# A change to a kernel

A Trainium2 kernel in raw Bass. Each change is traced through the code before it is run; then its result is given, and at the end why.

## The inputs

The reference program's inputs, by name, type and shape:

~~~text
x: float32 [8, 256, 512]
cond_2048: float32 [8, 512]
L0_cond_Wq: float32 [256, 256]
L0_cond_Wk: float32 [256, 256]
L0_cond_Wv: float32 [256, 256]
L0_cond_b: float32 [1]
L0_ffn_gate_W_packed: int32 [4096, 256]
L0_ffn_gate_scales: float32 [4096, 16]
L0_ffn_up_W_packed: int32 [4096, 256]
L0_ffn_up_scales: float32 [4096, 16]
L0_ffn_down_W_packed: int32 [512, 2048]
L0_ffn_down_scales: float32 [512, 128]
~~~

## The kernel

This version passes the check below. Parts that the changes do not touch are left out, as marked.

~~~python
from contextlib import ExitStack
import concourse.bass as bass
import numpy as np
from concourse import mybir
P = 128
B, C, T = 8, 256, 512
F = 4096
NHEAD, DH = 16, 16
CK = C // P
TT = T // P
BLOCK = 32
QUADS = NHEAD // 4
UNIT_HEADS = P // DH
HALF = 64
SLOTS = NHEAD // 2
SEED_ROW = 48
MAX_ROW = 51
STACK_ROWS = 53
SEED_Q = 1024.0
MASK_K = 32768.0
MAX_K = 16.0
SCORE_SCALE = DH ** -0.5
Y_SCALE = 64.0
W_SCALE = 64.0
I_SCALE = 64.0
CODE_SCALE = 2.0 ** 6
UNITS = F // P
GROUP = 4
CHUNKS = B * C // 512
STEPS = CHUNKS * UNITS
RING = 2 * GROUP
IN_RING = GROUP + 1
AHEAD_UNITS = 3
LAST_CHUNK = (CHUNKS - 1) * UNITS
LAST_SHARED = LAST_CHUNK // GROUP - 1
SOLO = 2
WORDS = 2 * P + 2 * P + 256
DQ_STEPS = 3
STACK_DMAS = 10
MAX_DMAS = 4
def build(nc, x, mask, bias, wq, wk, wv, packed, scales, out):
    f32, f16, f8, u32 = mybir.dt.float32, mybir.dt.float16, mybir.dt.float8e4, mybir.dt.uint32
    ALU, ACT, AX = mybir.AluOpType, mybir.ActivationFunctionType, mybir.AxisListType
    ctx = ExitStack()
    with ctx:
        def sb(name, shape, dt):
            return ctx.enter_context(nc.sbuf_tensor(name, shape, dt))
        def ps(name, shape, dt):
            return ctx.enter_context(nc.psum_tensor(name, shape, dt))
        def sem(name):
            return ctx.enter_context(nc.semaphore(name))
        y_hi = sb("y_hi", [P, TT, 4 * C], f16)
        y_lo = sb("y_lo", [P, TT, 4 * C], f16)
        w_ring = sb("w_ring", [P, RING, 2, 2, WORDS], f16)
        dq_nibbles = sb("dq_nibbles", [P, 2, 2, WORDS // 4], u32)
        dq_scales = sb("dq_scales", [P, 2, WORDS], f32)
        dq_size = sb("dq_size", [P, 2, WORDS // 4], u32)
        dq_code = sb("dq_code", [P, 2, WORDS // 4], u32)
        dq_w = sb("dq_w", [P, 2, WORDS], f32)
        w_dram = nc.dram_tensor("w_parts", [UNITS, P, 2, 2, WORDS], f16, kind="Internal").ap()
        big = sb("big", [P, 8192], f32)
        p_exp = big[:, :].rearrange("p (k e i q) -> p k e i q", k=TT, e=2, i=2)
        acc = sb("acc", [P, 4, T], f32)
        stack = NHEAD * T
        wide = sb("wide", [P, 3 * stack], f16)
        q_stack = wide[:, 0:stack].rearrange("p (b s q) -> p b s q", b=2, q=T)
        k_stack = wide[:, stack:2 * stack].rearrange("p (b s q) -> p b s q", b=2, q=T)
        v_words = TT * NHEAD * 32
        v_rows = wide[:, 2 * stack:2 * stack + 2 * v_words].bitcast(f32).rearrange(
            "p (k h d) -> p k h d", k=TT, h=NHEAD)
        parts = wide[:, 2 * stack + 2 * v_words:].rearrange("p (u n q) -> p u n q", u=2, q=T)
        qk = [[[parts[:, u, 2 * s + i, :] for i in range(2)] for u in range(2)] for s in range(2)]
        small = sb("small", [P, 2560], f32)
        x_in = small[:, 0:1024].rearrange("p (k t) -> p k t", k=CK)
        w_parts = [[small[:, 1024 + i * 512:1024 + (i + 1) * 512].bitcast(f16).rearrange(
            "p (e k o) -> p e k o", e=2, k=CK)[:, e] for e in range(2)] for i in range(3)]
        gelu = sb("gelu", [P, 2, T], f32)
        inter = sb("inter", [P, T], f32)
        av_sb = sb("av_sb", [P, T], f32)
        y_f = sb("y_f", [P, TT, 64], f32)
        y_rec = sb("y_rec", [P, TT, 4], f32)
        maxima = sb("maxima", [P, 2, 16], f32)
        max_rows = [sb("max_hi", [16, P], f16), sb("max_lo", [16, P], f16)]
        ident = sb("ident", [P, P], f32)
        any_key = sb("any_key", [P, B], f32)
        act_warm = sb("act_warm", [1, 1], f32)
        any_now = sb("any_now", [P, 1], f32)
        in_hi = sb("in_hi", [P, IN_RING, T], f16)
        in_lo = sb("in_lo", [P, IN_RING, T], f16)
        x_parts = [sb("x_hi", [P, 2, T], f16), sb("x_lo", [P, 2, T], f16)]
        w_proj = [big[:, 6400 + i * 512:6400 + (i + 1) * 512].rearrange("p (k o) -> p k o", k=CK) for i in range(3)]
        mask_all = big[:, 0:T]
        mask_b = big[0:B, 4096:4608]
        mask_s = big[0:B, 4608:5120]
        any_b = big[0:B, 5120:5121]
        bias_b = big[0:B, 5121:5122]
        bias_s = big[0:B, 5122:5123]
        bias_hi = big[0:B, 5124:5125].bitcast(f16)[:, 0:1]
        bias_lo = big[0:B, 5125:5126]
        seed = big[0:B, 5632:5632 + 768].bitcast(f16).rearrange("b (r t) -> b r t", r=3)
        any_dram = nc.dram_tensor("any_keys", [B, 1], f32, kind="Internal").ap()
        seed_dram = nc.dram_tensor("seed_rows", [B, 3, T], f16, kind="Internal").ap()
        qk_dram = nc.dram_tensor("qk_parts", [2, 4, DH, UNIT_HEADS, T], f16, kind="Internal").ap()
        psum = ps("psum", [P, 8, 512], f32)
        p_av, p_misc = psum[:, 6, :], psum[:, 7, :]
        def gate_bank(u):
            return psum[:, 0 if u > LAST_CHUNK and u % 2 else 2, :]
        def up_bank(u):
            return psum[:, 1 if u > LAST_CHUNK and u % 2 else 3, :]
        def score_bank(b, i):
            return 2 * i if b < SOLO else 0
        def out_bank(j, r):
            return psum[:, 2 + r % 2 if j < LAST_SHARED else 4 + r, :]
        proj_in = [sem(f"proj_in{i}") for i in range(3)]
        ident_in = sem("ident_in")
# ... lines 116 to 121 left out
        dve_own = sem("dve_own")
        act_own = sem("act_own")
        warm_in = sem("warm_in")
        any_set = sem("any_set")
        seed_out = sem("seed_out")
        x_loaded = sem("x_loaded")
        x_hi_s = sem("x_hi_s")
        x_lo_s = sem("x_lo_s")
        wp_hi_s = sem("wp_hi_s")
        wp_lo_s = sem("wp_lo_s")
        qk_proj = sem("qk_proj")
        qk_hi = sem("qk_hi")
        qk_lo = sem("qk_lo")
        v_proj = sem("v_proj")
        v_ready = sem("v_ready")
        qk_out = [sem("qk_out0"), sem("qk_out1")]
        stack_in = [sem("stack_in0"), sem("stack_in1")]
        max_mm = sem("max_mm")
        max_red = sem("max_red")
        max_t = sem("max_t")
        max_hi_s = sem("max_hi_s")
        max_lo_s = sem("max_lo_s")
        max_in = sem("max_in")
        score_mm = sem("score_mm")
        exp_done = sem("exp_done")
        av_done = sem("av_done")
        av_out = sem("av_out")
        y_t = sem("y_t")
        y_rec_s = sem("y_rec_s")
        y_norm = sem("y_norm")
        y_hi_s = sem("y_hi_s")
        y_lo_s = sem("y_lo_s")
# ... lines 154 to 171 left out
        pool_spare = nc.gpsimd.alloc_register("pool_spare")
        block = ctx.enter_context(nc.Block())
        AHEAD = 10
        PLAN = (
# ... lines 176 to 184 left out
        SHARED_PLAN = (
# ... lines 186 to 194 left out
        WORK = ("Q0", "K0", "Q1", "K1", "V0", "V1")
        def plan(g, first, last, shared):
            tile = AHEAD + sum(steps.split().count("m") for steps in PLAN[:g])
            for step in (SHARED_PLAN if shared else PLAN)[g].split():
                if step in ("A2", "A3", "AO", "Y", "YN") and first and g == 0:
                    continue
                if step in ("MT", "MH", "ML", "MV") and last and g == QUADS - 1:
                    continue
                if step[0] in "dhl" and (step[1] == "0") != first:
                    continue
                if step == "L2" and not first or step == "L3" and first:
                    continue
                if last and (step in ("X", "XH", "F0", "G1") or step[0:2] in WORK and step[0:2] != "V1"):
                    continue
                if step == "m":
                    quad, at = 1 + tile // 16, tile % 16
                    tile += 1
                    if not (last and quad >= QUADS):
                        yield step, (quad, at)
                else:
                    yield step, None
        def of_batch(b, g):
            return (b, g) if g < 4 else (b + 1, g - 4)
        def of_side(side, g):
            return side if g < 4 else 1 - side
        def head_of(g, e, i):
            return 8 * (g // 2) + 4 * e + 2 * (g % 2) + i
        def attention():
            for b in range(B):
                yield b, 0, "any", None
                for g in range(QUADS):
                    for step, arg in plan(g, b == 0, b == B - 1, b >= SOLO):
                        yield b, g, step, arg
            for step in "| A2 | A3 | AO | | Y | YN | |".split():
                yield B, 0, step, None
        def ffn(c):
            for u in range(UNITS * c, UNITS * (c + 1)):
                for step in ("G0", "G1", "G2", "G3", "U0", "U1", "U2", "U3"):
                    yield u, step, None
                if u >= GROUP and u % GROUP == 0:
                    for r in range(4):
                        for i in range(GROUP):
                            yield u, "D", (u // GROUP - 1, r, i)
            if c == CHUNKS - 1:
                for step in ("G0", "G1"):
                    yield STEPS, step, None
                for i in range(GROUP):
                    for r in range(4):
                        yield STEPS, "D", (STEPS // GROUP - 1, r, i)
        def schedule():
            steps = list(attention())
            ready = []
            for n, (b, g, step, _) in enumerate(steps):
                if step == "YN" and g == 0 and b >= SOLO and b % 2 == 0:
                    places = [m for m in range(n, len(steps)) if steps[m][2] == "|"]
                    ready.append(places[1] + 1)
            for b, g, step, arg in steps[:ready[0]]:
                yield "attention", b, g, step, arg
            for c in range(CHUNKS):
                rest = list(ffn(c))
                span = steps[ready[c]:ready[c + 1]] if c < CHUNKS - 1 else []
                left = sum(step == "|" for _, _, step, _ in span)
                for b, g, step, arg in span:
                    yield "attention", b, g, step, arg
                    if step == "|":
                        count = len(rest) // left
                        left -= 1
                        for u, name, part in rest[:count]:
                            yield "ffn", u, None, name, part
                        rest = rest[count:]
                for u, name, part in rest:
                    yield "ffn", u, None, name, part
        def wait_from(eng, sem, value):
            if not isinstance(value, int) or value > 0:
                eng.wait_ge(sem, value)
        def wait_apart(eng, spare, sem, value):
            eng.wait_ge(sem, value)
            eng.reg_mov(spare, 0)
        def group_free(eng, n):
            wait_from(eng, sum_mm, 4 * (n // GROUP - 1))
        def pair(value):
            return float(np.array([value, value], np.float16).view(np.float32)[0])
        def load_x(sp, b):
            sp.dma_start(x_in, x[b].rearrange("(k p) t -> p k t", p=P)).then_inc(x_loaded, 16)
        def load_unit(sp, n):
            wait_from(sp, w_f_s, n - 1)
            sp.dma_start(dq_nibbles[:, n % 2, 1], packed[n]).then_inc(dq_in[n % 2], 16)
            sp.dma_start(dq_scales[:, n % 2],
                         scales[n].unsqueeze(1).broadcast_to([8, 16, WORDS])).then_inc(dq_in[n % 2], 16)
        def spill_unit(sp, n):
            sp.wait_ge(w_lo_s, n + 1)
            sp.dma_start(w_dram[n], w_ring[:, n % RING]).then_inc(w_out[n % RING], 16)
        def reload_unit(sp, n):
            group_free(sp, n)
            if n < UNITS + RING:
                sp.wait_ge(w_out[n % RING], 16 * (UNITS // RING))
            sp.dma_start(w_ring[:, n % RING], w_dram[n % UNITS]).then_inc(w_in[n % RING], 16)
        def store_rows(sp, c):
            for r in range(4):
                sp.wait_ge(acc_add, 4 * ((c + 1) * UNITS // GROUP - 1) + r + 1)
                sp.dma_start(out[(4 * c + r) * P:(4 * c + r + 1) * P, :], acc[:, r, :]).then_inc(stored, 16)
        def load_rows(sp, c):
            wait_from(sp, stored, 64 * c)
            sp.dma_start(acc[:, :, :], x.rearrange("b (k p) t -> p (b k) t", p=P)[:, 4 * c:4 * c + 4, :]).then_inc(acc_in, 16)
        def store_qk(sp, b, u, side):
            sp.wait_ge(qk_lo, 4 * b + 2 * u + side + 1)
            for n in (2 * side, 2 * side + 1):
                sp.dma_start(qk_dram[u, n].rearrange("r h q -> h r q"), parts[:, u, n]).then_inc(qk_out[u], 16)
        def fill_half(eng, b, side, u, e):
            slots = slice(4 * u, 4 * u + 4)
            r, heads = HALF * e, slice(4 * e, 4 * e + 4)
            eng.dma_start(q_stack[r:r + 32, side, slots, :],
                          qk_dram[u, 0:1, :, heads].broadcast_to([2, DH, 4, T])).then_inc(stack_in[u], 16)
            eng.dma_start(q_stack[r + 32:r + 48, side, slots, :], qk_dram[u, 1, :, heads]).then_inc(stack_in[u], 16)
            eng.dma_start(k_stack[r:r + 32, side, slots, :], qk_dram[u, 2:4, :, heads]).then_inc(stack_in[u], 16)
            eng.dma_start(k_stack[r + 32:r + 48, side, slots, :], qk_dram[u, 2, :, heads]).then_inc(stack_in[u], 16)
            eng.dma_start(k_stack[r + SEED_ROW:r + SEED_ROW + 3, side, slots, :],
                          seed_dram[b].unsqueeze(1).broadcast_to([3, 4, T])).then_inc(stack_in[u], 16)
        def fill_stack(sp, b, side, u, again):
            sp.wait_ge(qk_out[u], 64 * b + 64)
            if again:
                sp.wait_ge(score_mm, 32 * (b - 2) + 16 * u + 16)
            for e in range(2):
                fill_half(sp, b, side, u, e)
        def move_max(sp, b, side, g):
            sp.wait_ge(max_lo_s, 4 * b + g + 1)
            for e in range(2):
                for i in range(2):
                    r = HALF * e + MAX_ROW + i
                    sp.dma_start(q_stack[r:r + 1, side, 2 * g:2 * g + 2, :].rearrange(
                        "o h (t q) -> o (h t) q", q=P), max_rows[i][8 * e:8 * e + 8, :]).then_inc(max_in, 16)
        def weight_f(pool, n):
            pool.wait_ge(dq_step, DQ_STEPS * n + DQ_STEPS)
            wait_from(pool, w_lo_s, n)
            nc.gpsimd.tensor_tensor(dq_w[:, :, :], dq_code[:, :, :].bitcast(f8),
                                    dq_scales[:, n % 2].unsqueeze(1).broadcast_to([P, 2, WORDS]),
                                    ALU.mult).then_inc(w_f_s, 1)
        def weight_hi(act, n):
            if n >= RING:
                group_free(act, n)
                act.wait_ge(w_out[n % RING], 16 * (n // RING))
            act.wait_ge(w_f_s, n + 1)
            nc.scalar.activation(w_ring[:, n % RING, 0], dq_w[:, :, :], ACT.Copy,
                                 scale=CODE_SCALE * W_SCALE).then_inc(w_hi_s, 1)
        def weight_lo(dve, n):
            dve.wait_ge(w_hi_s, n + 1)
            nc.vector.scalar_tensor_tensor(out=w_ring[:, n % RING, 1], in0=dq_w[:, :, :], scalar=CODE_SCALE * W_SCALE,
                                           in1=w_ring[:, n % RING, 0], op0=ALU.mult,
                                           op1=ALU.subtract).then_inc(w_lo_s, 1)
        def decode(dve, n, k):
            done, nibbles = DQ_STEPS * n, dq_nibbles[:, n % 2]
            if k == 0:
                dve.wait_ge(dq_in[n % 2], 32 * (n // 2) + 32)
                nc.vector.tensor_scalar(nibbles[:, 0], nibbles[:, 1], 4, None,
                                        ALU.logical_shift_left).then_inc(dq_step, 1)
            elif k == 1:
                dve.wait_ge(dq_step, done + 1)
                nc.vector.tensor_scalar(dq_size[:, :, :], nibbles, 2, 0x1C1C1C1C, ALU.logical_shift_right,
                                        ALU.bitwise_and).then_inc(dq_step, 1)
            else:
                dve.wait_ge(dq_step, done + 2)
                wait_from(dve, w_f_s, n)
                nc.vector.scalar_tensor_tensor(out=dq_code[:, :, :], in0=nibbles, scalar=0x80808080, in1=dq_size[:, :, :],
                                               op0=ALU.bitwise_and, op1=ALU.bitwise_or).then_inc(dq_step, 1)
# ... lines 359 to 415 left out
        def _(pool):
            for e in range(2):
                nc.gpsimd.memset(k_stack[HALF * e + 32:HALF * e + 64].bitcast(f32), pair(MAX_K)).then_inc(fixed, 1)
                pool.wait_ge(fixed, e + 1)
            nc.gpsimd.memset(v_rows[:, :, :, :], 0.0).then_inc(fixed, 1)
            pool.wait_ge(fixed, 3)
            nc.gpsimd.memset(v_rows[:, :, :, DH:DH + 1], 1.0 / Y_SCALE).then_inc(fixed, 1)
            pool.wait_ge(fixed, 4)
            nc.gpsimd.memset(ident[:, :], 0.0).then_inc(ident_in, 1)
            pool.wait_ge(ident_in, 1)
            nc.gpsimd.affine_select(out=ident[:, :], in_=ident[:, :], compare_op=ALU.not_equal, fill=1.0, base=0,
                                    pattern=[[-1, P]], channel_multiplier=1).then_inc(ident_in, 1)
            def split_y(b, g):
                q = 4 * b + g
                hi, lo = (y[:, :, b % 4 * C + g // 2 * P:b % 4 * C + g // 2 * P + P].rearrange(
                    "p t (e l c) -> p t e l c", e=2, l=2)[:, :, :, g % 2, :] for y in (y_hi, y_lo))
                f = y_f[:, :, :].rearrange("p t (e c) -> p t e c", e=2)
                if b >= 4:
                    pool.wait_ge(up_mm, UNITS * (b // 2 - 1))
                wait_apart(pool, pool_spare, y_norm, q + 1)
                nc.gpsimd.tensor_copy(hi, f).then_inc(y_hi_s, 1)
                wait_apart(pool, pool_spare, y_hi_s, q + 1)
                nc.gpsimd.tensor_tensor(lo, f, hi, ALU.subtract).then_inc(y_lo_s, 1)
            def x_low(b):
                pool.wait_ge(x_hi_s, b + 1)
                nc.gpsimd.tensor_tensor(x_parts[1][:, :, :], x_in, x_parts[0][:, :, :],
                                        ALU.subtract).then_inc(x_lo_s, 1)
            x_low(0)
            def inter_low(u):
                wait_apart(pool, pool_spare, in_hi_s, u + 1)
                nc.gpsimd.tensor_tensor(in_lo[:, u % IN_RING, :], inter[:, :], in_hi[:, u % IN_RING, :],
                                        ALU.subtract).then_inc(in_lo_s, 1)
            for kind, b, g, step, arg in schedule():
                if kind == "ffn":
                    u = b
                    if step == "G1" and u:
                        inter_low(u - 1)
                    elif step == "U0" and u + AHEAD_UNITS < UNITS:
                        weight_f(pool, u + AHEAD_UNITS)
                elif step == "YN":
                    split_y(*((b, g - 1) if g else (b - 1, 3)))
                elif step == "XH":
                    x_low(b + 1)
                elif step in ("d02", "d12", "d22") and b < SOLO:
                    weight_f(pool, int(step[1]))
        @block.scalar
        def _(act):
            def qk_part(b, side, u, first, bank):
                n = 4 * b + 2 * u + side
                if not first:
                    act.wait_ge(qk_out[u], 64 * b)
                    if side == 0 and u == 0:
                        act.wait_ge(any_set, b + 1)
                act.wait_ge(qk_proj, n + 1)
                scale = (1.0 if first else 1.0 / W_SCALE) if side else any_now[:, :]
                nc.scalar.activation(qk[side][u][0], bank, ACT.Copy, scale=scale).then_inc(qk_hi, 1)
            def v_part(b, u, first, scale):
                act.wait_ge(v_proj, 2 * b + u + 1)
                if not first:
                    act.wait_ge(av_done, 16 * (b - 1) + 8 * u + 8)
                nc.scalar.activation(v_rows[:, :, u * UNIT_HEADS:(u + 1) * UNIT_HEADS, 0:DH],
                                     p_misc.rearrange("p (k h d) -> p k h d", k=TT, h=UNIT_HEADS),
                                     ACT.Copy, scale=scale).then_inc(v_ready, 1)
            def x_high(b):
                act.wait_ge(x_loaded, 16 * b + 16)
                wait_from(act, v_proj, 2 * b)
                nc.scalar.copy(x_parts[0][:, :, :], x_in).then_inc(x_hi_s, 1)
            def max_part(b, g, first):
                q = 4 * b + g
                act.wait_ge(max_t, q + 1)
                if not (first and g == 0):
                    act.wait_ge(max_in, 16 * MAX_DMAS * q)
                nc.scalar.activation(max_rows[0][:, :], p_misc[0:16, 0:P], ACT.Copy,
                                     scale=-1.0 / MAX_K).then_inc(max_hi_s, 1)
            act.dma_start(mask_all, mask[0].partition_broadcast(P)).then_inc(mask_in, 16)
            act.dma_start(mask_b, mask).then_inc(seed_in, 16)
            act.dma_start(bias_b, bias.partition_broadcast(B)).then_inc(seed_in, 16)
# ... lines 493 to 495 left out
            for side in range(2):
                qk_part(0, side, 0, True, psum[:, side, :])
            store_qk(act, 0, 0, 1)
            for side in range(2):
                qk_part(0, side, 1, True, psum[:, 2 + side, :])
            for i in range(3):
                act.wait_ge(proj_in[i], 16)
                nc.scalar.activation(w_parts[i][0], w_proj[i], ACT.Copy, scale=W_SCALE).then_inc(wp_hi_s, 1)
            act.wait_ge(seed_out, 16)
            act.wait_ge(qk_out[0], 64)
# ... lines 506 to 510 left out
            def copy_av(q):
                act.wait_ge(av_done, 4 * q + 4)
                wait_from(act, y_t, q)
                nc.scalar.copy(av_sb[:, :], p_av).then_inc(av_out, 1)
            def gelu_part(u):
                act.wait_ge(gate_mm, u + 1)
                wait_from(act, inter_s, u - 1)
                nc.scalar.activation(gelu[:, u % 2, :], gate_bank(u), ACT.Gelu_apprx_tanh,
                                     scale=1.0 / (Y_SCALE * W_SCALE)).then_inc(gelu_s, 1)
            def inter_high(u):
                act.wait_ge(inter_s, u + 1)
                if u >= IN_RING:
                    act.wait_ge(sum_mm, 4 * ((u - IN_RING) // GROUP + 1))
                nc.scalar.copy(in_hi[:, u % IN_RING, :], inter[:, :]).then_inc(in_hi_s, 1)
            for kind, b, g, step, arg in schedule():
                if kind == "ffn":
                    u = b
                    if step == "G0" and u:
                        inter_high(u - 1)
                    elif step == "G1" and AHEAD_UNITS <= u + AHEAD_UNITS - 1 < UNITS:
                        weight_hi(act, u + AHEAD_UNITS - 1)
                    elif step == "G3":
                        gelu_part(u)
                    continue
                q, first = 4 * b + g, b == 0
                if step[0] == "S":
                    k, i = int(step[1]), int(step[2])
                    act.wait_ge(score_mm, 8 * q + 2 * k + i + 1)
                    wait_from(act, av_done, 4 * q - 3 + k)
                    bank = score_bank(b, i)
                    nc.scalar.activation(p_exp[:, k, :, i], psum[:, bank:bank + 2, :], ACT.Exp,
                                         scale=SCORE_SCALE).then_inc(exp_done, 1)
                elif step == "AO":
                    copy_av(q - 1)
                elif step == "MH":
                    max_part(*of_batch(b, g + 1), False)
                elif step == "MV":
                    nb, ng = of_batch(b, g + 1)
                    move_max(act, nb, of_side(b % 2, g + 1), ng)
                elif step[0:2] in WORK and step[2] == "h":
                    u = int(step[1])
                    if step[0] == "V":
                        v_part(b + 1 - u, u, first and u == 1, 1.0 / W_SCALE)
                    else:
                        qk_part(b + 1, "QK".index(step[0]), u, False, p_misc)
                elif step == "XH":
                    x_high(b + 1)
                elif step in ("h0", "h1", "h2") and b < SOLO:
                    weight_hi(act, int(step[1]))
        @block.vector
        def _(dve):
            nc.vector.memset(act_warm[:, :], 0.0).then_inc(warm_in, 1)
            for e in range(2):
                nc.vector.memset(q_stack[HALF * e + 32:HALF * e + 64].bitcast(f32), pair(SEED_Q)).then_inc(setup, 1)
            dve.wait_ge(mask_in, 16)
            nc.vector.reduce_max(any_now[:, :], mask_all, AX.X).then_inc(any_set, 1)
            dve.wait_ge(seed_in, 32)
            nc.vector.reduce_max(any_b, mask_b, AX.X).then_inc(dve_own, 1)
            nc.vector.tensor_scalar(mask_s, mask_b, 1.0, MASK_K, ALU.subtract, ALU.mult).then_inc(dve_own, 1)
            nc.vector.tensor_scalar(bias_s, bias_b, 1.0 / (SCORE_SCALE * SEED_Q), None, ALU.mult).then_inc(dve_own, 1)
            dve.wait_ge(dve_own, 3)
            nc.vector.tensor_scalar(seed[:, 0, :], mask_s, any_b, None, ALU.mult).then_inc(dve_own, 1)
            nc.vector.tensor_scalar(bias_s, bias_s, any_b, None, ALU.mult).then_inc(dve_own, 1)
            dve.wait_ge(dve_own, 5)
            nc.vector.tensor_copy(bias_hi, bias_s).then_inc(dve_own, 1)
            dve.wait_ge(dve_own, 6)
            nc.vector.tensor_tensor(bias_lo, bias_s, bias_hi, ALU.subtract).then_inc(dve_own, 1)
            nc.vector.tensor_scalar(mask_s, mask_b, 0.0, None, ALU.mult).then_inc(dve_own, 1)
            dve.wait_ge(dve_own, 8)
            nc.vector.tensor_scalar(seed[:, 1, :], mask_s, bias_hi, None, ALU.add).then_inc(setup, 1)
            nc.vector.tensor_scalar(seed[:, 2, :], mask_s, bias_lo, None, ALU.add).then_inc(setup, 1)
            def qk_part(b, side, u, bank, first):
                n = 4 * b + 2 * u + side
                dve.wait_ge(qk_hi, n + 1)
                scale = (1.0 if first else 1.0 / W_SCALE) if side else any_now[:, :]
                nc.vector.scalar_tensor_tensor(out=qk[side][u][1], in0=bank, scalar=scale, in1=qk[side][u][0],
                                               op0=ALU.mult, op1=ALU.subtract).then_inc(qk_lo, 1)
            def reduce_maximum(b, g, n):
                q = 4 * b + g
                if n == 0:
                    wait_from(dve, max_t, q - 1)
                dve.wait_ge(max_mm, 16 * q + n + 1)
                column = 8 * (n % 2) + n // 2
                nc.vector.reduce_max(maxima[:, g % 2, column:column + 1], psum[:, 4 + n % 2, :], AX.X).then_inc(max_red, 1)
            def reduce_pair(b, g, n, bank):
                q = 4 * b + g
                if n == 0:
                    wait_from(dve, max_t, q - 1)
                dve.wait_ge(max_mm, 16 * q + n + 2)
                nc.vector.reduce_max(maxima[:, g % 2, n // 2:n // 2 + 9:8], psum[:, bank:bank + 2, :],
                                     AX.X).then_inc(max_red, 2)
            def max_part(b, g):
                q = 4 * b + g
                dve.wait_ge(max_hi_s, q + 1)
                nc.vector.scalar_tensor_tensor(out=max_rows[1][:, :], in0=p_misc[0:16, 0:P], scalar=-1.0 / MAX_K,
                                               in1=max_rows[0][:, :], op0=ALU.mult,
                                               op1=ALU.subtract).then_inc(max_lo_s, 1)
            def normalise(q):
                dve.wait_ge(y_t, q + 1)
                nc.vector.reciprocal(y_rec[:, :, :], y_rows[:, :, :, DH]).then_inc(y_rec_s, 1)
                dve.wait_ge(y_rec_s, q + 1)
                wait_from(dve, y_lo_s, q)
                nc.vector.tensor_tensor(y_f[:, :, :].rearrange("p k (h d) -> p k h d", h=4), y_rows[:, :, :, 0:DH],
                                        y_rec[:, :, :].unsqueeze(3).broadcast_to([P, TT, 4, DH]),
                                        ALU.mult).then_inc(y_norm, 1)
            y_rows = p_av.rearrange("p (k h d) -> p k h d", k=TT, h=4)
            for side, u in ((0, 0), (1, 0), (0, 1), (1, 1)):
                qk_part(0, side, u, psum[:, 2 * u + side, :], True)
            for i in range(3):
                dve.wait_ge(wp_hi_s, i + 1)
                nc.vector.scalar_tensor_tensor(out=w_parts[i][1], in0=w_proj[i], scalar=W_SCALE, in1=w_parts[i][0],
                                               op0=ALU.mult, op1=ALU.subtract).then_inc(wp_lo_s, 1)
            for n in range(0, 16, 2):
                reduce_pair(0, 0, n, 4 - n % 4)
# ... lines 625 to 627 left out
            dve.wait_ge(any_in, 16)
            nc.vector.tensor_scalar(any_key[:, :], any_key[:, :], 1.0 / W_SCALE, None, ALU.mult).then_inc(dve_own, 1)
            dve.wait_ge(dve_own, 9)
            def inter_part(u):
                dve.wait_ge(gelu_s, u + 1)
                dve.wait_ge(up_mm, u + 1)
                wait_from(dve, in_lo_s, u)
                nc.vector.scalar_tensor_tensor(out=inter[:, :], in0=up_bank(u),
                                               scalar=I_SCALE / (Y_SCALE * W_SCALE),
                                               in1=gelu[:, u % 2, :], op0=ALU.mult, op1=ALU.mult).then_inc(inter_s, 1)
            def add_rows(j, r):
                dve.wait_ge(sum_mm, 4 * j + r + 1)
                if j % (UNITS // GROUP) == 0:
                    dve.wait_ge(acc_in, 16 * (j // (UNITS // GROUP)) + 16)
                else:
                    dve.wait_ge(acc_add, 4 * (j - 1) + r + 1)
                nc.vector.scalar_tensor_tensor(out=acc[:, r, :], in0=out_bank(j, r), scalar=1.0 / (I_SCALE * W_SCALE),
                                               in1=acc[:, r, :], op0=ALU.mult, op1=ALU.add).then_inc(acc_add, 1)
            for kind, b, g, step, arg in schedule():
                if kind == "ffn":
                    u, n = b, b + AHEAD_UNITS
                    if step[0] == "G" and step[1] in "012" and n < UNITS:
                        decode(dve, n, int(step[1]))
                    elif step == "G3" and AHEAD_UNITS <= n - 1 < UNITS:
                        weight_lo(dve, n - 1)
                    elif step == "U3":
                        inter_part(u)
                    elif step == "D" and arg[2] == GROUP - 1:
                        add_rows(arg[0], arg[1])
                elif step == "any":
                    if b < B - 1:
                        nc.vector.tensor_copy(any_now[:, :], any_key[:, b + 1:b + 2]).then_inc(any_set, 1)
                elif step == "m":
                    if b < SOLO:
                        reduce_maximum(*of_batch(b, arg[0]), arg[1])
                    elif arg[1] % 2:
                        reduce_pair(*of_batch(b, arg[0]), arg[1] - 1, 4)
                elif step == "ML":
                    max_part(*of_batch(b, g + 1))
                elif step == "YN":
                    normalise(4 * b + g - 1)
                elif step[0:2] in WORK and step[2] == "l":
                    qk_part(b + 1, "QK".index(step[0]), int(step[1]), p_misc, False)
                elif step[0] == "d" and b < SOLO:
                    decode(dve, int(step[1]), int(step[2]))
                elif step in ("l0", "l1", "l2") and b < SOLO:
                    weight_lo(dve, int(step[1]))
        @block.tensor
        def _(pe):
            def first_qk(side, u, bank):
                for k in range(CK):
                    last = nc.tensor.matmul(bank, w_proj[side][:, k, u * P:(u + 1) * P], x_in[:, k, :],
                                            start=(k == 0), stop=(k == CK - 1))
                last.then_inc(qk_proj, 1)
            def first_v():
                for t in range(TT):
                    for k in range(CK):
                        last = nc.tensor.matmul(p_misc[:, t * P:(t + 1) * P], x_in[:, k, t * P:(t + 1) * P],
                                                w_proj[2][:, k, 0:P], start=(k == 0), stop=(k == CK - 1))
                last.then_inc(v_proj, 1)
            def project_qk(side, u, k):
                for n, (i, j) in enumerate(((0, 0), (0, 1), (1, 0))):
                    last = nc.tensor.matmul(p_misc, w_parts[side][i][:, k, u * P:(u + 1) * P], x_parts[j][:, k, :],
                                            start=(k == 0 and n == 0), stop=(k == CK - 1 and n == 2))
                if k == CK - 1:
                    last.then_inc(qk_proj, 1)
            def project_v(u, i):
                for t in (2 * i, 2 * i + 1):
                    for k in range(CK):
                        for n, (a, c) in enumerate(((0, 0), (0, 1), (1, 0))):
                            last = nc.tensor.matmul(p_misc[:, t * P:(t + 1) * P], x_parts[a][:, k, t * P:(t + 1) * P],
                                                    w_parts[2][c][:, k, u * P:(u + 1) * P],
                                                    start=(k == 0 and n == 0), stop=(k == CK - 1 and n == 2))
                if i == 1:
                    last.then_inc(v_proj, 1)
            def max_tile(b, side, g, n, bank):
                if n == 0:
                    pe.wait_ge(stack_in[g // 2], 16 * STACK_DMAS * b + 16 * STACK_DMAS)
                e, i, t = n % 2, n // 8, n // 2 % 4
                rows, s = slice(HALF * e, HALF * e + MAX_ROW), 2 * g + i
                nc.tensor.matmul(psum[:, bank + e, :], q_stack[rows, side, s, t * P:(t + 1) * P],
                                 k_stack[rows, side, s, :], start=True, stop=True).then_inc(max_mm, 1)
            def early_tile(g, n):
                if (g, n) == (0, 2):
                    pe.wait_ge(qk_lo, 4)
                if n % 2 == 0:
                    wait_from(pe, max_red, 16 * g + n - 2)
                max_tile(0, 0, g, n, 4 - n // 2 % 2 * 2)
            def lone_tile(b, side, g, n):
                pe.wait_ge(max_red, 16 * (4 * b + g) + n - 1)
                max_tile(b, side, g, n, 4)
            def tile_pair(b, side, g, n):
                pe.wait_ge(max_red, 16 * (4 * b + g) + n)
                max_tile(b, side, g, n, 4)
                max_tile(b, side, g, n + 1, 4)
            def transpose_maxima(b, g):
                pe.wait_ge(max_red, 16 * (4 * b + g) + 16)
                nc.tensor.transpose(p_misc[0:16, 0:P], maxima[:, g % 2, :], ident[:, :]).then_inc(max_t, 1)
            def scores(b, side, g, k, i):
                n = 8 * (4 * b + g) + 2 * k + i
                if k == 0 and i == 0:
                    pe.wait_ge(max_in, 16 * MAX_DMAS * (4 * b + g) + 16 * MAX_DMAS)
                wait_from(pe, exp_done, n - 1 if b < SOLO else n)
                for e in range(2):
                    rows, s = slice(HALF * e, HALF * e + STACK_ROWS), 2 * g + i
                    last = nc.tensor.matmul(psum[:, score_bank(b, i) + e, :], k_stack[rows, side, s, k * P:(k + 1) * P],
                                            q_stack[rows, side, s, :], start=True, stop=True)
                last.then_inc(score_mm, 1)
            def product_v(b, g, k):
                q = 4 * b + g
                pe.wait_ge(exp_done, 8 * q + 2 * k + 2)
                if k == 0:
                    pe.wait_ge(v_ready, 2 * b + g // 2 + 1)
                    wait_from(pe, y_norm, q)
                for e in range(2):
                    for i in range(2):
                        r = 64 * e + 32 * i
                        last = nc.tensor.matmul(p_av[r:r + 32, :], v_rows[:, k, head_of(g, e, i), :],
                                                p_exp[:, k, e, i, :], start=(k == 0), stop=(k == TT - 1))
                last.then_inc(av_done, 1)
            def transpose_y(q):
                pe.wait_ge(av_out, q + 1)
                for t in range(TT):
                    last = nc.tensor.transpose(p_av[:, t * P:(t + 1) * P], av_sb[:, t * P:(t + 1) * P], ident[:, :])
                last.then_inc(y_t, 1)
            pe.wait_ge(x_loaded, 16)
            for u in range(2):
                for side in range(2):
                    pe.wait_ge(proj_in[side], 16)
                    first_qk(side, u, psum[:, 2 * u + side, :])
            pe.wait_ge(proj_in[2], 16)
            first_v()
            for n in range(16):
                early_tile(0, n)
            pe.wait_ge(v_ready, 1)
            pe.wait_ge(ident_in, 2)
            transpose_maxima(0, 0)
            for n in range(AHEAD):
                early_tile(1, n)
            def three_products(dst, u, cols, k):
                w, c = w_ring[:, u % RING], u // UNITS % 2
                cols = slice(cols + k // 2 * P, cols + k // 2 * P + P)
                hi, lo = (y[:, k, 512 * c:512 * c + 512] for y in (y_hi, y_lo))
                nc.tensor.matmul(dst, w[:, 0, k % 2, cols], hi, start=(k == 0), stop=False)
                nc.tensor.matmul(dst, w[:, 0, k % 2, cols], lo, start=False, stop=False)
                return nc.tensor.matmul(dst, w[:, 1, k % 2, cols], hi, start=False, stop=(k == TT - 1))
            def wait_bank(u, used, freed):
                if u > LAST_CHUNK:
                    wait_from(pe, freed, u - 1)
                elif u > GROUP and u % GROUP == 1:
                    pe.wait_ge(acc_add, 4 * (u // GROUP - 1) + used + 3)
                else:
                    wait_from(pe, freed, u)
            def gate(u, k):
                if k == 0:
                    if u % UNITS == 0:
                        pe.wait_ge(y_lo_s, 8 * (u // UNITS) + 8)
                    if u < UNITS:
                        pe.wait_ge(w_lo_s, u + 1)
                    else:
                        pe.wait_ge(w_in[u % RING], 16 * (u // RING - UNITS // RING) + 16)
                    wait_bank(u, 0, gelu_s)
                last = three_products(gate_bank(u), u, 0, k)
                if k == TT - 1:
                    last.then_inc(gate_mm, 1)
            def up(u, k):
                if k == 0:
                    wait_bank(u, 1, inter_s)
                last = three_products(up_bank(u), u, 2 * P, k)
                if k == TT - 1:
                    last.then_inc(up_mm, 1)
            def down(j, r, i):
                u = GROUP * j + i
# ... lines 801 to 816 left out
                if i == GROUP - 1:
                    last.then_inc(sum_mm, 1)
            misc = None
            for kind, b, g, step, arg in schedule():
# ... lines 821 to 863 left out
def by_parity(a, axis):
    shape = a.shape
    a = a.reshape(*shape[:axis], shape[axis] // 256, 128, 2, *shape[axis + 1:])
    return a.swapaxes(axis + 1, axis + 2).reshape(shape)
def kernel(**inputs):
# ... lines 869 to 872 left out
    def ffn_units(gate, up, down):
        r = gate.shape[0] // 2
        g, u = (a.reshape(2, r, F // P, P).transpose(2, 1, 0, 3).reshape(F // P, r, 2 * P) for a in (gate, up))
        d = down.reshape(F // 256, r, 2, 256).transpose(0, 2, 1, 3).reshape(F // P, r, 256)
        return np.ascontiguousarray(np.concatenate([g, u, d], axis=2))
# ... lines 878 to 892 left out
    args = {k: nc.dram_tensor(k, v.shape, mybir.dt.from_np(v.dtype), kind="ExternalInput").ap()
            for k, v in arrays.items()}
    out = nc.dram_tensor("out", (B * C, T), mybir.dt.float32, kind="ExternalOutput").ap()
# ... lines 896 to 900 left out
~~~

## The check

Each version is built for the chip and then run in the instruction-level simulator with its race detector on. The run must end, and the outputs must be finite and agree with the reference within bounds. A version can fail by a data race, a semaphore race, a deadlock, NaN or inf, wrong values, a read of memory that it has not written, or a refusal by the build. The simulator fills memory that was never written with NaN and refuses most reads of bytes that still belong to an earlier tile.

## Change 1, to the kernel above

~~~diff
--- before.py
+++ after.py
@@ -34,6 +34,7 @@
 LAST_CHUNK = (CHUNKS - 1) * UNITS
 LAST_SHARED = LAST_CHUNK // GROUP - 1
 SOLO = 2
+HALVED = 4
 WORDS = 2 * P + 2 * P + 256
 DQ_STEPS = 3
 STACK_DMAS = 10
@@ -60,6 +61,8 @@
         w_dram = nc.dram_tensor("w_parts", [UNITS, P, 2, 2, WORDS], f16, kind="Internal").ap()
         big = sb("big", [P, 8192], f32)
         p_exp = big[:, :].rearrange("p (k e i q) -> p k e i q", k=TT, e=2, i=2)
+        p_new = big[:, 0:2048].rearrange("p (n e q) -> p n e q", n=2, e=2)
+        p_half = big[:, 2048:8192].bitcast(f16).rearrange("p (s c e i q) -> p s c e i q", s=3, c=2, e=2, i=2)
         acc = sb("acc", [P, 4, T], f32)
         stack = NHEAD * T
         wide = sb("wide", [P, 3 * stack], f16)
@@ -68,6 +71,8 @@
         v_words = TT * NHEAD * 32
         v_rows = wide[:, 2 * stack:2 * stack + 2 * v_words].bitcast(f32).rearrange(
             "p (k h d) -> p k h d", k=TT, h=NHEAD)
+        v_half = wide[:, 2 * stack:2 * stack + 2 * v_words].rearrange(
+            "p (k h c d) -> p k h c d", k=TT, h=NHEAD, c=2)
         parts = wide[:, 2 * stack + 2 * v_words:].rearrange("p (u n q) -> p u n q", u=2, q=T)
         qk = [[[parts[:, u, 2 * s + i, :] for i in range(2)] for u in range(2)] for s in range(2)]
         small = sb("small", [P, 2560], f32)
@@ -134,6 +139,11 @@
         qk_lo = sem("qk_lo")
         v_proj = sem("v_proj")
         v_ready = sem("v_ready")
+        v_hi_s = sem("v_hi_s")
+        v_cleared = sem("v_cleared")
+        v_summed = sem("v_summed")
+        p_hi_s = sem("p_hi_s")
+        p_lo_s = sem("p_lo_s")
         qk_out = [sem("qk_out0"), sem("qk_out1")]
         stack_in = [sem("stack_in0"), sem("stack_in1")]
         max_mm = sem("max_mm")
@@ -270,6 +280,10 @@
         def wait_apart(eng, spare, sem, value):
             eng.wait_ge(sem, value)
             eng.reg_mov(spare, 0)
+        def half_slot(b, g, k):
+            return (4 * (4 * (b - HALVED) + g) + k) % 3
+        def v_slice(u):
+            return v_half[:, :, u * UNIT_HEADS:(u + 1) * UNIT_HEADS]
         def group_free(eng, n):
             wait_from(eng, sum_mm, 4 * (n // GROUP - 1))
         def pair(value):
@@ -440,6 +454,16 @@
                 pool.wait_ge(x_hi_s, b + 1)
                 nc.gpsimd.tensor_tensor(x_parts[1][:, :, :], x_in, x_parts[0][:, :, :],
                                         ALU.subtract).then_inc(x_lo_s, 1)
+            def p_high(b, g, k, i):
+                kk = 4 * (4 * b + g) + k
+                pool.wait_ge(av_done, kk - 2)
+                wait_apart(pool, pool_spare, exp_done, 2 * kk + i + 1)
+                nc.gpsimd.tensor_copy(p_half[:, half_slot(b, g, k), 0, :, i], p_new[:, i]).then_inc(p_hi_s, 1)
+            def clear_v(u):
+                wait_apart(pool, pool_spare, av_done, 16 * (HALVED - 1) + 8 * u + 8)
+                nc.gpsimd.memset(v_slice(u)[:, :, :, 0, DH:32], 0.0).then_inc(v_cleared, 1)
+                wait_apart(pool, pool_spare, v_cleared, u + 1)
+                nc.gpsimd.memset(v_slice(u)[:, :, :, 0, DH:DH + 1], 1.0 / Y_SCALE).then_inc(v_summed, 1)
             x_low(0)
             def inter_low(u):
                 wait_apart(pool, pool_spare, in_hi_s, u + 1)
@@ -456,6 +480,10 @@
                     split_y(*((b, g - 1) if g else (b - 1, 3)))
                 elif step == "XH":
                     x_low(b + 1)
+                elif step[0] == "S" and b >= HALVED:
+                    p_high(b, g, int(step[1]), int(step[2]))
+                elif step in ("V0h", "V1h") and b + 1 - int(step[1]) == HALVED:
+                    clear_v(int(step[1]))
                 elif step in ("d02", "d12", "d22") and b < SOLO:
                     weight_f(pool, int(step[1]))
         @block.scalar
@@ -473,6 +501,11 @@
                 act.wait_ge(v_proj, 2 * b + u + 1)
                 if not first:
                     act.wait_ge(av_done, 16 * (b - 1) + 8 * u + 8)
+                if b >= HALVED:
+                    nc.scalar.activation(v_slice(u)[:, :, :, 0, 0:DH],
+                                         p_misc.rearrange("p (k h d) -> p k h d", k=TT, h=UNIT_HEADS),
+                                         ACT.Copy, scale=scale).then_inc(v_hi_s, 1)
+                    return
                 nc.scalar.activation(v_rows[:, :, u * UNIT_HEADS:(u + 1) * UNIT_HEADS, 0:DH],
                                      p_misc.rearrange("p (k h d) -> p k h d", k=TT, h=UNIT_HEADS),
                                      ACT.Copy, scale=scale).then_inc(v_ready, 1)
@@ -538,6 +571,12 @@
                     act.wait_ge(score_mm, 8 * q + 2 * k + i + 1)
                     wait_from(act, av_done, 4 * q - 3 + k)
                     bank = score_bank(b, i)
+                    if b >= HALVED:
+                        n = 8 * (q - 4 * HALVED) + 2 * k + i
+                        wait_from(act, p_lo_s, n - 1)
+                        nc.scalar.activation(p_new[:, i], psum[:, bank:bank + 2, :], ACT.Exp,
+                                             scale=SCORE_SCALE).then_inc(exp_done, 1)
+                        continue
                     nc.scalar.activation(p_exp[:, k, :, i], psum[:, bank:bank + 2, :], ACT.Exp,
                                          scale=SCORE_SCALE).then_inc(exp_done, 1)
                 elif step == "AO":
@@ -643,7 +682,24 @@
                     dve.wait_ge(acc_add, 4 * (j - 1) + r + 1)
                 nc.vector.scalar_tensor_tensor(out=acc[:, r, :], in0=out_bank(j, r), scalar=1.0 / (I_SCALE * W_SCALE),
                                                in1=acc[:, r, :], op0=ALU.mult, op1=ALU.add).then_inc(acc_add, 1)
+            def p_low(b, g, k, i):
+                kk = 4 * (4 * b + g) + k
+                dve.wait_ge(p_hi_s, 2 * (kk - 16 * HALVED) + i + 1)
+                dve.wait_ge(av_done, kk - 2)
+                slot = p_half[:, half_slot(b, g, k), :, :, i]
+                nc.vector.tensor_tensor(slot[:, 1], p_new[:, i], slot[:, 0], ALU.subtract).then_inc(p_lo_s, 1)
+            def v_low(b, u):
+                dve.wait_ge(v_hi_s, 2 * (b - HALVED) + u + 1)
+                nc.vector.scalar_tensor_tensor(out=v_slice(u)[:, :, :, 1, 0:DH],
+                                               in0=p_misc.rearrange("p (k h d) -> p k h d", k=TT, h=UNIT_HEADS),
+                                               scalar=1.0 / W_SCALE, in1=v_slice(u)[:, :, :, 0, 0:DH],
+                                               op0=ALU.mult, op1=ALU.subtract).then_inc(v_ready, 1)
+            late = None
             for kind, b, g, step, arg in schedule():
+                if kind == "attention" and (step[0] == "S" and b >= HALVED or (b, step) == (B, "A2")):
+                    if late:
+                        p_low(*late)
+                    late = (b, g, int(step[1]), int(step[2])) if step[0] == "S" else None
                 if kind == "ffn":
                     u, n = b, b + AHEAD_UNITS
                     if step[0] == "G" and step[1] in "012" and n < UNITS:
@@ -668,6 +724,8 @@
                     normalise(4 * b + g - 1)
                 elif step[0:2] in WORK and step[2] == "l":
                     qk_part(b + 1, "QK".index(step[0]), int(step[1]), p_misc, False)
+                elif step in ("V0h", "V1h") and b + 1 - int(step[1]) >= HALVED:
+                    v_low(b + 1 - int(step[1]), int(step[1]))
                 elif step[0] == "d" and b < SOLO:
                     decode(dve, int(step[1]), int(step[2]))
                 elif step in ("l0", "l1", "l2") and b < SOLO:
@@ -733,8 +791,26 @@
                     last = nc.tensor.matmul(psum[:, score_bank(b, i) + e, :], k_stack[rows, side, s, k * P:(k + 1) * P],
                                             q_stack[rows, side, s, :], start=True, stop=True)
                 last.then_inc(score_mm, 1)
+            def product_v_halves(b, g, k):
+                q = 4 * b + g
+                pe.wait_ge(p_lo_s, 8 * (q - 4 * HALVED) + 2 * k + 2)
+                if k == 0:
+                    pe.wait_ge(v_ready, 2 * b + g // 2 + 1)
+                    pe.wait_ge(v_summed, g // 2 + 1)
+                    wait_from(pe, y_norm, q)
+                for n, (c, d) in enumerate(((0, 0), (0, 1), (1, 0))):
+                    for e in range(2):
+                        for i in range(2):
+                            r = 64 * e + 32 * i
+                            last = nc.tensor.matmul(p_av[r:r + 32, :], v_half[:, k, head_of(g, e, i), c, :],
+                                                    p_half[:, half_slot(b, g, k), d, e, i, :],
+                                                    start=(k == 0 and n == 0), stop=(k == TT - 1 and n == 2))
+                last.then_inc(av_done, 1)
             def product_v(b, g, k):
                 q = 4 * b + g
+                if b >= HALVED:
+                    product_v_halves(b, g, k)
+                    return
                 pe.wait_ge(exp_done, 8 * q + 2 * k + 2)
                 if k == 0:
                     pe.wait_ge(v_ready, 2 * b + g // 2 + 1)
~~~

### Trace

1. Hunks in order.
 - `HALVED = 4`.
 - Views of `big`: `p_new` on words 0:2048, `p_half` on 2048:8192 as f16. View of the V words: `v_half`.
 - New semaphores `v_hi_s`, `v_cleared`, `v_summed`, `p_hi_s`, `p_lo_s`.
 - Helpers `half_slot` (modulo 3) and `v_slice`.
 - Pool: `p_high` and `clear_v`, called at S steps and at V0h/V1h.
 - Scalar: `v_part` writes `v_slice(u)[..., 0, 0:DH]`; S steps write `p_new[:, i]`.
 - Vector: `p_low` delayed by one S step through `late`; `v_low` at V0h/V1h.
 - PE: `product_v_halves`, twelve f16 matmuls per k into `p_av`.

2. Sizes. `p_new` is 2·2·512 = 2048 words, which fits 0:2048. `p_half` is 3·2·2·2·512 = 12288 f16 = 6144 words, which fits 2048:8192. `v_half` is 4·16·2·32 = 4096 f16 = `2 * v_words`. No SBUF is added. `p_half[:, s, 0, :, i]`, `slot[:, 1]` and `p_new[:, i]` are all [128, 2, 512], so the shapes agree.

3. Does batch 4 overwrite batch 3's exponentials too early? `p_new` covers the old `p_exp` k=0 and slots 0, 1, 2 cover k=1, 2, 3.
 - At q=16, k=0, the exponential waits `av_done` 4·16-3+0 = 61, which is quad 15's k=0 product. That closes `p_new`.
 - `p_high` at kk=64 waits 62, the product of k=1, and writes slot 0. At kk=65 it waits 63 for slot 1, and at kk=66 it waits 64 for slot 2.
 - At kk=67 slot 0 is reused and the wait is 65, the product of kk=64. At the last, kk=127, `half_slot` = 63 % 3 = 0, previously used at kk=124, and the wait 125 is exactly that product. Closed.

4. Is `p_new` rewritten before both readers finish? The exponential at local n waits `p_lo_s` n-1, which means the low part of n-2, the earlier user of the same i. `p_low` waits `p_hi_s` `2 * (kk - 16 * HALVED) + i + 1`, so the pool's read has finished too. At n=2 the wait is 1, and index 0 is done. Closed by `wait_from(act, p_lo_s, n - 1)`.

5. V bytes. One head is 128 bytes: c=0 is old words 0..15 and c=1 is old words 16..31. The old 1/64 in word 16 lies at c=1, d=0:2, and `v_low` overwrites d 0:16. Words 24..31 (c=1, d 16:32) are zero from the first memset. c=0, d 16:32 held old V words 8..15; `clear_v` zeroes them and then puts 1/64 at d=16. The sum column therefore receives p_hi + p_lo through c=0 and zero through c=1. All bytes are written before PE reads, by `v_ready` and `v_summed`.

6. Are those V writes early? For b=4, u=0 the scalar engine waits `av_done` 16·3+8 = 56, which is quads 12 and 13 done, the users of heads 0..7. `clear_v(0)` waits 56 as well; `clear_v(1)` waits 64. `v_low` follows `v_hi_s`. The scalar and pool writes cover disjoint d. Closed.

7. Does `v_ready` with two incrementing engines count wrongly? Scalar supplies 1..8 and Vector 9..16. `v_low(4,0)` waits `v_hi_s` 1, issued later on Scalar than `v_part(3,1)` if V1 of batch 3 precedes V0 of batch 4. The plan tables are left out, but V0's own wait for 56 puts it after quads 0 and 1 of batch 3. The p_misc hand-over is in left-out lines; `v_low` is the last reader and carries `v_ready`. No fault shows.

8. PE product. Each 32-partition quadrant gets `start` only at k=0, n=0 and `stop` at k=3, n=2. The Trainium skill (PSUM page) says the zero region is the bank times the quadrants written, so the four chains stay independent. Both operands are f16, [128, 32] and [128, 512]. `p_lo_s` 8·(q-16)+2k+2 counts both i, and at the last quad and k it reaches 128. The final `p_low` is flushed at `(b, step) == (B, "A2")`, before the last products.

9. Can the delay deadlock? `p_low` of (k, 1) runs at the position of S(k+1, 0). It is safe if A_k stands later than that. A2 and A3 fall in the following quad, which suggests a lag of about two steps, but the plan lines are left out. No cycle is shown in the printed lines.

10. Operand legality of the new instructions.
 - `p_high`: copy with two free dims, SBUF on both sides, legal for the pool.
 - `clear_v`: a memset over SBUF.
 - `p_low`: `tensor_tensor` with two free dims.
 - `v_hi`: the activation has the same three free dims as the old `v_rows` write.

11. `v_low` is `scalar_tensor_tensor` with output `v_slice(u)[:, :, :, 1, 0:DH]`. Strides in f16: k 16·64 = 1024 with count 4, h 64 with count 8, d 1 with count 16. 8·64 = 512 is not 1024, so k and h do not fold; 16 is not 64, so h and d do not fold. Output and in1 both need three free dims. in0 in `p_misc` is contiguous.

12. Does that instruction have room for three? The Trainium skill (DVE scalar operands) says the layout of three 3-D patterns, `s3s3d3_tt`, has no immediate. Here the scalar is the immediate `1.0 / W_SCALE`. By size, a 3-D pattern with a 4-byte start and three 2-byte step/count pairs is 16 bytes, so three take 48 of 64 bytes, which is consistent with no room for an immediate.

13. Comparison with every other printed `scalar_tensor_tensor`: `weight_lo`, `decode`, the weight split, `qk_part`, `inter_part` and `add_rows` all have at most two free dims. `split_y` uses three free dims (t, e, c), but with `tensor_tensor`, which carries no immediate. `v_low` is thus the first to ask for an immediate together with 3-D output and in1. The exact layout of `scalar_tensor_tensor` is not stated, so the refusal is inferred.

14. Values: exponentials are bounded by the subtracted maximum, so f16 pairs lose little, and three products keep roughly 20 bits. No accuracy fault appears.

15. Weighing: the orderings of `p_new`, `p_half` and V all close, and the semaphore counts agree. The one operand that does not close is `v_low`'s pair of three-dim patterns beside an immediate; it would be met at build, before any run. The forecast is a refusal by the build, with a pass as the alternative should the instruction hold such patterns.

Verdict before the run: the build refuses it (chance of passing: 36 in 100).

### Result

The version was refused by the build.

~~~text
AssertionError: scalar_tensor_tensor: in1 lowers to [[24576, 128], [1024, 4], [64, 8], [1, 16]], which has 3 free dimensions of more than one element; the compiler back end takes at most two besides the partition dimension (contiguous dimensions merge: slice or rearrange the operand so that they do, or issue one scalar_tensor_tensor per outer index) (the compiler back end: "ScalarTensorTensor instruction requires 2D or 3D inputs")
  line 972, in kernel: build(nc, out=out, **args)
  line 599, in build: @block.vector
  line 728, in _: v_low(b + 1 - int(step[1]), int(step[1]))
  line 693, in v_low: nc.vector.scalar_tensor_tensor(out=v_slice(u)[:, :, :, 1, 0:DH],
~~~

## Trying a fix

Steps 11 and 13 found it: `v_low`'s in1 keeps k, h and d apart, the message's [1024, 4], [64, 8], [1, 16], where `scalar_tensor_tensor` takes two free dimensions. The output has the same strides. One instruction per k leaves two, while `v_ready` must still rise once.

~~~diff
--- before.py
+++ after.py
@@ -143,4 +143,5 @@
         v_cleared = sem("v_cleared")
         v_summed = sem("v_summed")
+        v_lo_s = sem("v_lo_s")
         p_hi_s = sem("p_hi_s")
         p_lo_s = sem("p_lo_s")
@@ -691,8 +692,13 @@
             def v_low(b, u):
                 dve.wait_ge(v_hi_s, 2 * (b - HALVED) + u + 1)
-                nc.vector.scalar_tensor_tensor(out=v_slice(u)[:, :, :, 1, 0:DH],
-                                               in0=p_misc.rearrange("p (k h d) -> p k h d", k=TT, h=UNIT_HEADS),
-                                               scalar=1.0 / W_SCALE, in1=v_slice(u)[:, :, :, 0, 0:DH],
-                                               op0=ALU.mult, op1=ALU.subtract).then_inc(v_ready, 1)
+                for t in range(TT):
+                    if t == TT - 1:
+                        dve.wait_ge(v_lo_s, (TT - 1) * (2 * (b - HALVED) + u + 1))
+                    nc.vector.scalar_tensor_tensor(out=v_slice(u)[:, t, :, 1, 0:DH],
+                                                   in0=p_misc[:, t * P:(t + 1) * P].rearrange(
+                                                       "p (h d) -> p h d", h=UNIT_HEADS),
+                                                   scalar=1.0 / W_SCALE, in1=v_slice(u)[:, t, :, 0, 0:DH],
+                                                   op0=ALU.mult, op1=ALU.subtract).then_inc(
+                                                       v_ready if t == TT - 1 else v_lo_s, 1)
             late = None
             for kind, b, g, step, arg in schedule():
~~~

Each part now has only h and d as free dimensions. Three parts raise `v_lo_s`; the fourth waits for them and raises `v_ready`, so one count still covers all reads of `p_misc` and all low values. The eight calls reach 24 on `v_lo_s`. The remaining risk is a second fault hidden by the refusal, such as a cycle through the delayed `p_low` in the left-out plan. A pass is likelier. Chance of passing: 71 in 100.

The patched version passed the check.

The run confirms that two free dimensions per operand are accepted and that a `v_ready` raised by the fourth part satisfies the check; the patched version was not run on a chip. It cures the fault and keeps the change. It gives up the single instruction: there are now four, the last held until `v_lo_s` counts the other three. Whether that wait is needed was not tested alone. No other printed `scalar_tensor_tensor` needs mending.

## Why change 1 failed

The limit is the one that the build states for `scalar_tensor_tensor`: two free dimensions of more than one element, counted after contiguous ones merge. Before the change the V words were written by a ScalarE activation, which takes the same k, h and d apart, and no printed Vector instruction wrote that slice. `v_low` is the first to put it into `scalar_tensor_tensor`; its `in0` in `p_misc` is contiguous and merges.

On a chip. The build refuses this version, so no program exists and nothing reaches a chip.

The trace in hindsight. The forecast of a refusal was right. Step 11 decided it by showing that k, h and d do not fold. Steps 12 and 13 reached the limit by inference from `s3s3d3_tt` and its missing immediate; the message gives a flat limit and mentions no immediate. Recounted, step 13 has a slip: it claims to compare every other printed `scalar_tensor_tensor` but leaves out the Vector `max_part`, which has one free dimension, so its conclusion stands. Steps 7 and 9 rested on left-out plan lines, and step 14 on an estimate. The refusal settled none of these, as nothing was run. The patched version leaves `late` and the earlier waits in place and adds one on `v_lo_s`; its pass shows no deadlock, race or value out of bounds for that version in the simulator.

To carry over. When a new `scalar_tensor_tensor` works on a slice of a multi-dimensional view, write each operand's steps and counts, merge only where step times count equals the next step, and check that at most two free dimensions of more than one element remain.
